# A change to a kernel

A Trainium2 kernel in raw Bass. Each change is traced through the code before it is run; then its result is given, and at the end why.

## The inputs

The reference program's inputs, by name, type and shape:

~~~text
L0_attn_hidden_states: float32 [4, 256, 512]
L0_attn_Wqkv: float32 [512, 544]
L0_attn_Wo: float32 [512, 512]
L0_ffn_router_w: float32 [512, 16]
L0_ffn_router_b: float32 [16]
L0_ffn_router_bias: float32 [16]
L0_ffn_ew1: float32 [16, 512, 128]
L0_ffn_eb1: float32 [16, 128]
L0_ffn_ew2: float32 [16, 512, 128]
L0_ffn_eb2: float32 [16, 128]
L0_ffn_ew3: float32 [16, 128, 512]
L0_ffn_eb3: float32 [16, 512]
L0_ffn_sw1: float32 [512, 256]
L0_ffn_sb1: float32 [256]
L0_ffn_sw2: float32 [512, 256]
L0_ffn_sb2: float32 [256]
L0_ffn_sw3: float32 [256, 512]
L0_ffn_sb3: float32 [512]
~~~

## The kernel

This version passes the check below. Parts that the changes do not touch are left out, as marked.

~~~python
from contextlib import ExitStack
import numpy as np
import concourse.bass as bass
from concourse import mybir
from concourse.alu_op_type import AluOpType as ALU
F32 = mybir.dt.float32
BF16 = mybir.dt.bfloat16
I32 = mybir.dt.int32
U32 = mybir.dt.uint32
ACT = mybir.ActivationFunctionType
AX_X = mybir.AxisListType.X
ds = bass.ds
P = 128
BATCH, SEQ, DIM = 4, 256, 512
TOKENS = BATCH * SEQ
NT = TOKENS // P
KC = DIM // P
E, GROUPS, INTER = 16, 4, 128
SHARED = 256
CHOICES = 2
JOBS = CHOICES * TOKENS // P + E - 1
JOBS_LEAST = CHOICES * TOKENS // P
ROWS_Y = CHOICES * TOKENS
EG = 4
FIRST = 6
AHEAD = 2
LEAD = 5
LAST = LEAD
BIASED = 3
DVE_TURNED = (5, 7)
EARLY = 2
JP = 32
HEADS, HD = 32, 16
QT = SEQ // P
NEG = -1e30
EPS = 1e-5
QPART = (0, 0, 0, 1, 1, 2)
KPART = (0, 1, 2, 0, 1, 0)
STEP = 16
STEPS = P // STEP - 1
SPREAD = len(QPART)
R_REST = SPREAD * HD
R_MAX = R_REST + 6 + QT * STEPS
ROWS = R_MAX + 3
GPART = (0, 0, 0, 1, 1, 2)
EPART = (0, 1, 2, 0, 1, 0)
GROWS = len(GPART) * (E + 1)
C_ID, C_IOTA, C_PIDX, C_ROW, C_PART, C_END = 0, 128, 256, 257, 273, 275
B_UP, B_ONE, B_ID, B_MASK, B_END = 0, 128, 256, 384, 512
def bf16_parts(a):
    parts, rest = [], a.astype(np.float64)
    for _ in range(3):
        bits = rest.astype(np.float32).view(np.uint32)
        bits = (bits + 0x7FFF + ((bits >> 16) & 1)) & np.uint32(0xFFFF0000)
        part = bits.astype(np.uint32).view(np.float32)
        parts.append(part)
        rest = rest - part
    return np.stack(parts)
def shape_constants():
    i = np.arange(P)
# ... lines 61 to 76 left out
    rows_q = np.concatenate([
        np.broadcast_to(bf16_parts(slopes)[:, :, None], (3, HEADS, SEQ)),
        bf16_parts(-slopes[:, None] * pos[None, :])])
    at = np.arange(SEQ)
    steps = [(t, n) for t in range(QT) for n in range(1, STEPS + 1)]
    step_q = np.stack([np.where((at // P == t) & (at % P // STEP < n), NEG, 0.0) for t, n in steps])
    step_k = np.stack([(at // P == t) & (at % P // STEP == n) for t, n in steps])
    rows_q = np.concatenate([rows_q, np.broadcast_to(step_q[:, None, :], (len(steps), HEADS, SEQ))]).astype(np.float32)
    rows_k = np.concatenate([np.tile(pos, (3, 1)), np.ones((3, SEQ)), step_k, np.ones((3, SEQ))])
    rows_k = np.repeat(rows_k[:, None, :], BATCH, 1).astype(np.float32)
    return {"const_f": const_f, "const_b": const_b, "rows_q": np.ascontiguousarray(rows_q), "rows_k": rows_k}
def build(nc, x_in, wqkv_in, wo_in, rw_in, rb_in, rbias_in, ew1, eb1, ew2, eb2, ew3, eb3,
          sw1, sb1, sw2, sb2, sw3, sb3, const_f, const_b, rows_q, rows_k, out):
    with ExitStack() as ctx:
        def sb(name, shape, dt=F32):
            return ctx.enter_context(nc.sbuf_tensor(name, shape, dt))
        sems = {}
        def sem(name):
            if name not in sems:
                sems[name] = ctx.enter_context(nc.semaphore(name))
            return sems[name]
        xn_dram = nc.dram_tensor("xn_dram", (TOKENS, DIM), F32).ap()
        y_dram = nc.dram_tensor("y_dram", (ROWS_Y, DIM), F32).ap()
        q_dram = nc.dram_tensor("q_dram", (BATCH, 3, DIM, SEQ), BF16).ap()
        k_dram = nc.dram_tensor("k_dram", (BATCH, HD, len(KPART), SEQ), BF16).ap()
        m_dram = nc.dram_tensor("m_dram", (2, 3, QT * HEADS, P), BF16).ap()
# ... lines 103 to 134 left out
        WORDS = 16912
        arena = sb("arena", [P, WORDS])
        used = {"ffn": 0, "att": 0}
        def view(kind, shape, dt=F32, at=None):
            n = int(np.prod(shape[1:]))
            words = n if dt != BF16 else (n + 1) // 2
            if at is None:
                at = used[kind]
                used[kind] += words
                assert used[kind] <= WORDS, (kind, used[kind])
            v = arena[0:shape[0], at:at + words]
            if dt != F32:
                v = v.bitcast(dt)
            if len(shape) == 2:
                return v
            names = "abcd"[:len(shape) - 1]
            return v.rearrange(f"p ({' '.join(names)}) -> p {' '.join(names)}",
                               **{c: s for c, s in zip(names, shape[1:])})
        xn = view("ffn", [P, NT, DIM])
        yg = view("ffn", [P, NT, CHOICES, DIM], at=0)
        xnT = view("ffn", [P, NT, KC, P])
        sg = view("ffn", [P, 2, SHARED])
# ... lines 157 to 167 left out
        xgT = view("ffn", [P, 2, KC, P])
        onehot_p = view("ffn", [P, CHOICES * NT, P], BF16, at=xg_at)
        onehot_j = view("ffn", [P, CHOICES * NT, 2, JP], BF16, at=xg_at + CHOICES * NT * P // 2)
        jcmp = view("ffn", [E, JP, E], at=xg_at + CHOICES * NT * P // 2 + CHOICES * NT * JP)
        ysb = view("ffn", [P, 3, DIM])
        lgT = view("ffn", [P, 2 * P])
# ... lines 174 to 199 left out
        ebj = view("ffn", [P, 2, JP])
        jex = view("ffn", [1, JP], I32)
        jm = view("ffn", [1, 1], I32)
        later = view("ffn", [1, E // EG - 1])
        need = view("ffn", [1, E // EG - 1], I32)
# ... lines 205 to 214 left out
        vv = view("att", [P, BATCH, QT, 32])
        kp = view("att", [HD, 3, SEQ], BF16, at=aT_at)
        kvT = view("att", [2 * HD, SEQ])
        used["att"] = max(used["att"], early)
# ... lines 219 to 223 left out
        pr = view("att", [P, 2, 2, 3 * 2 * P])
        xaT = (xaT0, view("att", [P, KC, SEQ], at=pr_at))
        rb = view("att", [P, 2, SEQ], at=pr_at + KC * SEQ)
        qp = view("att", [P, 3, KC, SEQ], BF16, at=pr_at + 2 * 3 * 2 * P)
        def pr_blocks(par, pair):
            return pr[:, par, pair, :].rearrange("p (n h q) -> p n h q", n=3, h=2)
        ps = ctx.enter_context(nc.psum_tensor("ps", [P, 8, 512], F32))
        PS_GU, PS_HT, PS_Y, PS_XT, PS_MISC = 0, 2, 3, 5, 7
# ... lines 232 to 235 left out
        PS_ST, PS_S, PS_O, PS_A = 0, 4, 6, 7
        def z_bank(t):
            return PS_HT if t == 7 else PS_Y + t % 2
        def bc(ap, shape):
            return ap.to_broadcast(shape)
        e3f = xgT[0:GROWS, 0].rearrange("p c q -> p (c q)")
        e3t = xgT[0:GROWS, 1].rearrange("p c q -> p (c q)")
        block = ctx.enter_context(nc.Block())
        LN = ((range(0, NT // 2), range(NT // 2, NT)), tuple(range(QT * b, QT * (b + 1)) for b in range(BATCH)))
        ITEMS = (0, 1, None, 2, 3)
        K_RUNS = ((0, 3), (3, 2), (5, 1))
        FIRST_COUNTS = ((1, 2),) * 8 + ((2, 2),) * 2
        def first_heads(b, n):
            i = len(ITEMS) * (b - 2) + n
            at = sum(c for counts in FIRST_COUNTS[:i] for c in counts)
            half = at + FIRST_COUNTS[i][0]
            return range(at, half), range(half, half + FIRST_COUNTS[i][1])
        def xa_bank(b, t):
            return PS_S + t if b < 2 else PS_S
        def m_bank(b, half):
            return PS_S if (b, half) == (0, 0) else PS_A
        def at_bank(b, t):
            return PS_O if b + 1 == BATCH and t == 1 else PS_A
        Q_INS = (16 * (len(QPART) + 1), 16 * len(QPART))
        def experts_in(eng, e, part):
            w = (ew1, ew2)[part]
            eng.dma_start(w12[:, e:e + EG, :, part * INTER:(part + 1) * INTER].rearrange("p e c f -> p (e c) f"),
                          w[e:e + EG].rearrange("e (c p) f -> p (e c) f", p=P)).then_inc(sem(f"ew_in{e // EG}"), 16)
        def k_rows(eng, b):
            eng.dma_start(kT[0:R_REST, b], k_dram[b].rearrange("d r t -> (d r) t")).then_inc(sem(f"q_in{b % 2}0"), 16)
        def ffn_sp(f):
# ... lines 267 to 278 left out
            if f == 0:
                nc.sync.dma_start(wkv, wqkv_in[:, DIM:].rearrange("(c p) n -> p c n", p=P)).then_inc(sem("wqkv_in"), 16)
            nc.sync.wait_ge(sem("jex"), f + 1)
            rest = nc.sync.value_load(jm[:], min_val=JOBS_LEAST // 2 - AHEAD, max_val=JOBS // 2 - AHEAD)
            outs = nc.sync.to_reg(16 * rest + 32)
            nc.sync.wait_ge(sem(f"y_out{f}_1"), outs)
            nc.sync.wait_ge(sem(f"y_out{f}_0"), outs)
            nc.sync.wait_ge(sem("y_end"), 16 * (f + 1))
            def y_rows(tiles):
                for t in tiles:
                    nc.sync.dma_start(yg[:, t], y_dram.rearrange("(c n) d -> n c d", c=CHOICES)[t * P:(t + 1) * P]).then_inc(sem(f"yg{t}"), 16)
# ... lines 290 to 299 left out
        def att_sp():
            sp = nc.sync
            def outs(b, items=range(len(ITEMS))):
                for n in items:
                    c = ITEMS[n]
                    sp.wait_ge(sem("parts"), len(ITEMS) * b + n + 1)
                    if c is None:
                        for at, count in K_RUNS:
                            sp.dma_start(k_dram[b, :, at:at + count], kp[:, 0:count]).then_inc(sem("k_out"), 16)
                    else:
                        sp.dma_start(q_dram[b, :, c * P:(c + 1) * P, :].rearrange("k p t -> p k t"), qp[:, :, c, :]).then_inc(sem(f"q_out{c}"), 16)
# ... lines 311 to 323 left out
            def m_rows(b, half):
                p = b % 2
                heads = slice(half * HEADS // 2, (half + 1) * HEADS // 2)
                rows = [slice(q * HEADS + heads.start, q * HEADS + heads.stop) for q in range(QT)]
                sp.wait_ge(sem("m_parts"), 2 * b + half + 1)
                for q in range(QT):
                    sp.dma_start(m_dram[p, :, rows[q], :].rearrange("k r q -> r k q"), mp[rows[q]]).then_inc(sem("m_out"), 16)
                sp.wait_ge(sem("m_out"), 32 * (2 * b + half + 1))
                for q in range(QT):
                    sp.dma_start(qside[R_MAX:ROWS, p, heads, q * P:(q + 1) * P], m_dram[p, :, rows[q], :]).then_inc(sem(f"m_in{half}"), 16)
# ... lines 334 to 358 left out
                sp.dma_start(x[:, n:n + 2, :], x_in[n * P:(n + 2) * P, :].rearrange("(t p) d -> p t d", p=P)).then_inc(sem(f"x_in{n // 2}"), 16)
            sp.wait_ge(sem("pool_set"), 1)
            sp.dma_start(rw[:, :, 0:E], rw_in.rearrange("(c p) e -> p c e", p=P)).then_inc(sem("small_in"), 16)
            sp.dma_start(rbc[:, 0, :], rb_in.partition_broadcast(P)).then_inc(sem("small_in"), 16)
            sp.dma_start(rbc[:, 1, :], rbias_in.partition_broadcast(P)).then_inc(sem("small_in"), 16)
            sp.dma_start(shb[:, 0, :], sb1.rearrange("(c p) -> p c", p=P), allow_slow_non_contiguous=True).then_inc(sem("shb_in"), 16)
            sp.dma_start(shb[:, 1, :], sb2.rearrange("(c p) -> p c", p=P), allow_slow_non_contiguous=True).then_inc(sem("shb_in"), 16)
            for n in range(len(EPART)):
                sp.dma_start(e3f[n * E:(n + 1) * E, :], eb3).then_inc(sem("e3_in"), 16)
            sp.dma_start(e3f[len(EPART) * E:, :], sb3.partition_broadcast(len(EPART))).then_inc(sem("e3_in"), 16)
            sp.dma_start(eb[:, 0:INTER], eb1).then_inc(sem("bias_in"), 16)
            sp.dma_start(eb[:, INTER:], eb2).then_inc(sem("bias_in"), 16)
            experts_in(sp, 0, 1)
            ffn_sp(0)
            att_sp()
            ffn_sp(1)
            for t in range(NT):
                sp.wait_ge(sem("comb"), NT + t + 1)
                sp.dma_start(out[t * P:(t + 1) * P, :], x[:, t, :]).then_inc(sem("stored"), 16)
            sp.wait_ge(sem("stored"), 16 * NT)
        def bias_parts():
            pool = nc.gpsimd
            pool.wait_ge(sem("e3_in"), 16 * (len(EPART) + 1))
            pool.wait_ge(sem("cf_in"), 16)
            done = [0]
            def link(ins):
                done[0] += 1
                ins.then_inc(sem("e3"), 1)
                pool.wait_ge(sem("e3"), done[0])
            for n in range(2):
                link(pool.tensor_copy(e3x[:], e3f))
                link(pool.tensor_scalar(e3t, e3x[:], cf[0:GROWS, C_PART + n:C_PART + n + 1], None, ALU.mult))
                link(pool.tensor_tensor(e3f, e3f, e3t, ALU.subtract))
            link(pool.tensor_copy(e3x[:], e3f))
        def gate_parts(f):
            pool = nc.gpsimd
            done = [4 * f]
            def link(ins):
                done[0] += 1
                ins.then_inc(sem("gparts"), 1)
                pool.wait_ge(sem("gparts"), done[0])
            def part(n, count=1):
                return gparts[:, :, n * E:(n + count) * E].rearrange("p t (n e) -> p t n e", e=E)
            pool.wait_ge(sem("gate"), f + 1)
            for n in range(len(GPART)):
                pool.memset(gparts[:, :, len(GPART) * E + n], 1.0 if GPART[n] == 0 else 0.0)
            link(pool.tensor_copy(part(0, 3), bc(gate[:, :, None, :], [P, NT, 3, E])))
            link(pool.tensor_tensor(grest[:], gate[:], part(0)[:, :, 0, :], ALU.subtract))
            link(pool.tensor_copy(part(3, 2), bc(grest[:, :, None, :], [P, NT, 2, E])))
            link(pool.tensor_tensor(part(5)[:, :, 0, :], grest[:], part(3)[:, :, 0, :], ALU.subtract))
        def ln_rstd(f, n):
            nc.gpsimd.wait_ge(sem("var"), 2 * f + n + 1)
            at = slice(LN[f][n][0], LN[f][n][-1] + 1)
            nc.gpsimd.tensor_tensor(rstd[:, at], varE[:, at], neghalf[:, at], ALU.pow).then_inc(sem("rstd"), 1)
        def ffn_pool(f):
            pool = nc.gpsimd
            if f == 0:
                ln_rstd(0, 0)
                ln_rstd(0, 1)
                bias_parts()
            gate_parts(f)
            pool.wait_ge(sem("jex"), f + 1)
            rest = pool.value_load(jm[:], min_val=JOBS_LEAST // 2 - AHEAD, max_val=JOBS // 2 - AHEAD)
            pool.wait_ge(sem("xn_out"), 16 * NT * f + 16 * NT)
            pool.wait_ge(sem("list"), f + 1)
            def gather(j):
                if j >= 4:
                    pool.wait_ge(sem(f"xgt{f}"), j - 3 if j < 6 else j - 1)
                place, n = (xg_first[:, j - 2, :], j) if j in (2, 3) else (xg[:, j % 2, :], j % 2)
                pool.indirect_dma_start(place, None, xn_dram,
                                        bass.IndirectOffsetOnAxis(ap=listu[:, j:j + 1], axis=0)).then_inc(sem(f"xg{f}_{n}"), 16)
            def scatter(rows, buf, done):
                pool.indirect_dma_start(y_dram, bass.IndirectOffsetOnAxis(ap=rows, axis=0), ysb[:, buf, :], None,
                                        bounds_check=ROWS_Y - 1, oob_is_err=False).then_inc(sem(done), 16)
            def scatter_known(j):
                pool.wait_ge(sem(f"y_sb{f}"), j + 1)
                scatter(rowu[:, j:j + 1], j % 2, f"y_out{f}_{j % 2}")
            for j in range(LEAD):
                gather(j)
            for j in range(LEAD, JOBS_LEAST + 1):
                gather(j)
                scatter_known(j - LEAD)
            for i in range(JOBS_LEAST // 2 + 1, JOBS // 2 + 1):
                with pool.If_lt(pool.to_reg(i - 1 - AHEAD), pool.to_reg(rest)):
                    for j in (2 * i - 1, 2 * i):
                        gather(j)
                        scatter_known(j - LEAD)
            last = [pool.to_reg(2 * rest + k + 1) for k in range(LAST)]
            for k, done in enumerate(last):
                pool.wait_ge(sem("rowl"), f + 1)
                pool.wait_ge(sem(f"y_sb{f}"), done)
                par = k % 2
                if k == LAST - 1:
                    scatter(rowl[:, k:k + 1], 2, "y_end")
                else:
                    scatter(rowl[:, k:k + 1], par, f"y_out{f}_{par}")
        def att_rstd(b):
            nc.gpsimd.wait_ge(sem("a_var"), b + 1)
            nc.gpsimd.tensor_tensor(rstd[:, 2 * b:2 * b + 2], varE[:, 2 * b:2 * b + 2], neghalf[:, 0:2], ALU.pow).then_inc(sem("a_rstd"), 1)
        def att_pool():
            pool = nc.gpsimd
            def parts(b, n):
                c, i = ITEMS[n], len(ITEMS) * b + n
                r, low = (rb[:, i % 2], qp[:, :, c, :]) if c is not None else (rb[0:HD, i % 2], kp)
                pool.wait_ge(sem("rest"), i + 1)
                pool.tensor_copy(low[:, 1, :], r).then_inc(sem("part"), 1)
                pool.wait_ge(sem("part"), i + 1)
                pool.tensor_tensor(low[:, 2, :], r, low[:, 1, :], ALU.subtract).then_inc(sem("parts"), 1)
            att_rstd(0)
            att_rstd(1)
            pool.wait_ge(sem("comb"), NT // 2)
            pool.dma_start(qside[R_REST:R_MAX, 0], rows_q).then_inc(sem("rows_in"), 16)
            pool.dma_start(kT[R_REST:ROWS], rows_k).then_inc(sem("rows_in"), 16)
            for n in range(4):
                parts(0, n)
            att_rstd(2)
            parts(0, 4)
            for n in range(2):
                parts(1, n)
            att_rstd(3)
            parts(1, 2)
            pool.wait_ge(sem("comb"), NT)
            for n in range(3, len(ITEMS)):
# ... lines 482 to 485 left out
                    parts(b, n)
            def later_zero(n):
                for pair in range(2):
                    pool.wait_ge(sem("exp"), 2 * n + pair + 1)
                    diagonal = pr_blocks(n % 2, pair)[:, 0:3:2]
                    pool.affine_select(diagonal, diagonal, [[0, 2], [0, 2], [1, P]], ALU.is_ge, 0.0,
                                       base=0, channel_multiplier=-1).then_inc(sem("sel"), 1)
            for b in range(BATCH):
                for q in range(HEADS // 4):
                    later_zero(8 * b + q)
                    if q == 1 and b >= 2:
                        ln_rstd(1, b - 2)
            ln_rstd(1, 2)
            ln_rstd(1, 3)
        @block.gpsimd
        def _(pool):
            pool.memset(rw[:], 0.0).then_inc(sem("pool_set"), 1)
            pool.dma_start(cb[:], const_b).then_inc(sem("cb_in"), 16)
            pool.memset(neghalf[:], -0.5).then_inc(sem("pool_set"), 1)
            for g in range(1, E // EG):
                pool.memset(mark[:, g:g + 1], 0.0).then_inc(sem(f"ew_in{g}"), 1)
            pool.wait_ge(sem("pool_set"), 2)
            ffn_pool(0)
            att_pool()
            ffn_pool(1)
        def xn_bank(f, t):
            return (PS_XT if f == 0 else PS_S) + t % 2
        def xnT_copy(f, t):
            nc.scalar.wait_ge(sem("xt"), NT * f + t + 1)
            if f == 0 and t > DVE_TURNED[0]:
                nc.scalar.wait_ge(sem("xnT"), t)
            nc.scalar.copy(xnT[:, t].rearrange("p c q -> p (c q)"), ps[:, xn_bank(f, t), :]).then_inc(sem("xnT"), 1)
        def ffn_act(f):
            act = nc.scalar
            def shared_silu(t):
                act.wait_ge(sem("s_gu"), NT * f + t + 1)
                if f == 0 and t == 0:
                    act.wait_ge(sem("shb_in"), 32)
                act.activation(sg[:, t % 2, :], ps[:, PS_GU + t % 2, 0:SHARED], ACT.Silu, bias=shb[:, 0, t % 2:t % 2 + 1]).then_inc(sem("s_silu"), 1)
            if f == 1:
                shared_silu(0)
            for t in range(NT) if f == 0 else LN[1][-1]:
                if f == 1 or t not in DVE_TURNED:
                    xnT_copy(f, t)
            if f == 1:
                shared_silu(1)
            act.wait_ge(sem("lt"), f + 1)
            act.copy(lgT[:], ps[:, PS_XT, 0:2 * P]).then_inc(sem("lgT"), 1)
            act.wait_ge(sem("lg"), f + 1)
            act.activation(t16[:].rearrange("p t e -> p (t e)"), lg[:].rearrange("p t e -> p (t e)"), ACT.Exp).then_inc(sem("rexp"), 1)
            def shared(first, last):
                for t in range(first, last):
                    if t == 4 + f:
                        for n in range(2):
                            act.wait_ge(sem("gt"), 2 * f + n + 1)
                            act.copy(gateT[:, 4 * n:4 * n + 4, :].rearrange("e t q -> e (t q)"), ps[0:GROWS, PS_XT + n, :]).then_inc(sem("gateT"), 1)
                    if not (f == 1 and t < EARLY):
                        shared_silu(t)
            def expert(j):
                return act.value_load(jex[0:1, ds(j, 1)], min_val=0, max_val=E - 1)
            shared(0, FIRST - 1)
            act.wait_ge(sem("jex"), f + 1)
            rest = act.value_load(jm[:], min_val=JOBS_LEAST // 2 - AHEAD, max_val=JOBS // 2 - AHEAD)
            first = [expert(j) for j in range(3)]
            if f == 0:
                act.wait_ge(sem("need"), 1)
                counts = [act.value_load(need[0:1, g - 1:g], min_val=1, max_val=49) for g in range(1, E // EG)]
            shared(FIRST - 1, FIRST)
            if f == 0:
                act.wait_ge(sem("ew_in0"), 48)
                for g in range(1, E // EG):
                    act.wait_ge(sem(f"ew_in{g}"), counts[g - 1])
            def gather_copy(j, par):
                act.wait_ge(sem(f"xgt{f}"), j + 1)
                act.copy(xgT[:, par].rearrange("p c q -> p (c q)"), ps[:, PS_XT + par, :]).then_inc(sem(f"xgT{f}"), 1)
            def silu(j, par):
                act.wait_ge(sem(f"gu{f}"), j + 1)
                act.activation(sg[:, par, 0:INTER], ps[:, PS_GU + par, 0:P], ACT.Silu, bias=ebj[:, 0, ds(j, 1)]).then_inc(sem(f"silu{f}"), 1)
            def weights_copy(j, par, e):
                if not (type(j) is int and j < 2):
                    act.wait_ge(sem(f"gu{f}"), j - 1)
                act.copy(wj[:, par].rearrange("p c f -> p (c f)"), w12[:, ds(e, 1)].rearrange("p a c f -> p (a c f)")).then_inc(sem(f"wj{f}"), 1)
            weights_copy(0, 0, first[0])
            weights_copy(1, 1, first[1])
            act.wait_ge(sem("job_bias"), f + 1)
            act.copy(ebj[:].rearrange("p n j -> p (n j)"), ps[:, PS_HT, 0:2 * JP]).then_inc(sem("ebj"), 1)
            gather_copy(0, 0)
            gather_copy(1, 1)
            act.wait_ge(sem("ebj"), f + 1)
            silu(0, 0)
            gather_copy(2, 0)
            weights_copy(2, 0, first[2])
            if f == 0:
                for g in range(1, E // EG):
                    act.wait_ge(sem(f"ew_in{g}"), 49)
            with act.Fori(0, rest + 1) as i:
                e3 = expert(2 * i + 3)
                silu(2 * i + 1, 1)
                gather_copy(2 * i + 3, 1)
                weights_copy(2 * i + 3, 1, e3)
                e4 = expert(2 * i + 4)
                silu(2 * i + 2, 0)
                gather_copy(2 * i + 4, 0)
                weights_copy(2 * i + 4, 0, e4)
            silu(2 * rest + 3, 1)
            silu(2 * rest + 4, 0)
            shared(FIRST, NT)
        def att_act():
            act = nc.scalar
            def xa_copy(b, tiles):
                if b >= 2:
                    act.wait_ge(sem("a_q"), KC * (b - 1))
                    act.wait_ge(sem("a_k"), b - 1)
                for t in tiles:
                    act.wait_ge(sem("a_xt"), QT * b + t + 1)
                    act.copy(xaT[b % 2][:, :, t * P:(t + 1) * P],
                             ps[:, xa_bank(b, t), :].rearrange("p (c q) -> p c q", c=KC)).then_inc(sem("a_xaT"), 1)
            def item(b, n):
                c = ITEMS[n]
                if c is None:
                    act.wait_ge(sem("a_k"), b + 1)
                    if b >= 1:
                        act.wait_ge(sem("k_out"), 16 * len(K_RUNS) * b)
                        act.wait_ge(sem("a_v"), b)
                    act.mul(kp[:, 0, :], ps[0:HD, PS_A, 0:SEQ], HD ** -0.5)
                    act.copy(kvT[:], ps[0:2 * HD, PS_A, 0:SEQ]).then_inc(sem("kvT"), 1)
                else:
                    act.wait_ge(sem("a_q"), KC * b + c + 1)
                    if b >= 1:
                        act.wait_ge(sem(f"q_out{c}"), 16 * b)
                    act.copy(qp[:, 0, c, :], ps[:, PS_ST + c, 0:SEQ]).then_inc(sem("q1"), 1)
            def outputs(n):
                act.wait_ge(sem("pv"), n + 1)
                if n >= 1:
                    act.wait_ge(sem("ot"), n)
                act.copy(oT[:], ps[:, PS_O, 0:SEQ]).then_inc(sem("oT"), 1)
            def turned(b, t):
                act.wait_ge(sem("a_at"), QT * b + t + 1)
                act.copy(aT[t].rearrange("p c q -> p (c q)"), ps[:, at_bank(b, t), :]).then_inc(sem("a_aT"), 1)
# ... lines 625 to 676 left out
        def ln_sums(tiles):
            dve = nc.vector
            dve.wait_ge(sem(f"x_in{tiles[0] // 2}"), 16)
            for t in tiles:
                ins = dve.bn_stats(st[:, t, :], x[:, t, :])
            if tiles[-1] in (LN[0][0][-1], LN[0][1][-1]):
                ins.then_inc(sem("ln"), 1)
        def ln_stats(f, n):
# ... lines 685 to 693 left out
            dve.wait_ge(sem("ln"), 2 * n + 2 if f == 0 else 5 + n)
            at = slice(tiles[0], tiles[-1] + 1)
            dve.tensor_scalar(varE[:, at], mv[:, at, 1], EPS, None, ALU.add).then_inc(sem("var"), 1)
        def ln_rows(f, t):
            dve = nc.vector
            dve.wait_ge(sem("rstd"), 2 * f + 1 + [t in tiles for tiles in LN[f]].index(True))
            dve.tensor_scalar(xn[:, t, :], x[:, t, :], mv[:, t, 0:1], rstd[:, t:t + 1],
                              ALU.subtract, ALU.mult).then_inc(sem("xn"), 1)
        def ffn_dve(f):
# ... lines 703 to 705 left out
            def link(ins):
                count[0] += 1
                ins.then_inc(chain, 1)
                dve.wait_ge(chain, count[0])
            def shared_h(t):
                dve.wait_ge(sem("s_silu"), NT * f + t + 1)
                if f == 0 and t == 0:
                    dve.wait_ge(sem("shb_in"), 32)
                if t >= 4:
                    dve.wait_ge(sem("s_z"), NT * f + 2 * (t // 2) - 2)
                dve.scalar_tensor_tensor(out=hidden[t // 2 % 2][:, t % 2, :], in0=ps[:, PS_GU + t % 2, SHARED:],
                                         scalar=shb[:, 1, t % 2:t % 2 + 1], in1=sg[:, t % 2, :],
                                         op0=ALU.add, op1=ALU.mult).then_inc(sem("s_h"), 1)
# ... lines 719 to 733 left out
            else:
                ln_stats(1, BATCH - 1)
                for t in LN[1][-1]:
                    ln_rows(1, t)
                shared_h(0)
                shared_h(1)
            def logits():
                if f == 0:
                    dve.wait_ge(sem("cf_in"), 16)
                    dve.wait_ge(sem("small_in"), 48)
                dve.wait_ge(sem("logit"), f + 1)
                link(dve.tensor_tensor(lg[:].rearrange("p (j c) e -> p j c e", c=2), ps_logit,
                                       bc(rbc[:, 0:1, None, :], [P, NT // 2, 2, E]), ALU.add))
                link(dve.tensor_reduce(red[:], lg[:], AX_X, ALU.max))
                dve.tensor_tensor(lg[:], lg[:], bc(red[:, :, None], [P, NT, E]), ALU.subtract).then_inc(sem("lg"), 1)
            def scores():
                dve.wait_ge(sem("rexp"), f + 1)
                link(dve.tensor_reduce(red[:], t16[:], AX_X, ALU.add))
                link(dve.reciprocal(red[:], red[:]))
                link(dve.tensor_tensor(t16[:], t16[:], bc(red[:, :, None], [P, NT, E]), ALU.mult))
                link(dve.tensor_tensor(sc[:], t16[:], bc(rbc[:, 1:2, :], [P, NT, E]), ALU.add))
            def groups(between):
                link(dve.memset(gm8[:], -3e38))
                link(dve.tensor_reduce(gm8[:, :, 0:GROUPS], sc[:].rearrange("p t (g j) -> p t g j", g=GROUPS), AX_X, ALU.max))
                for t in range(NT):
                    ins = dve.max(gtop[:, t, :], gm8[:, t, :])
                link(ins)
                for t in range(NT):
                    ins = dve.max_index(gidx[:, t, :], gtop[:, t, :], gm8[:, t, :])
                link(ins)
                between()
                link(dve.tensor_copy(idxf[:], gidx[:, :, 0:2]))
                iota4 = bc(iota[:, None, 0:GROUPS], [P, NT, GROUPS])
                dve.tensor_tensor(keep[:], iota4, bc(idxf[:, :, 0:1], [P, NT, GROUPS]), ALU.is_equal)
                link(dve.tensor_tensor(keep2[:], iota4, bc(idxf[:, :, 1:2], [P, NT, GROUPS]), ALU.is_equal))
                link(dve.tensor_tensor(keep[:], keep[:], keep2[:], ALU.add))
                link(dve.tensor_scalar(keep[:], keep[:], -NEG, NEG, ALU.mult, ALU.add))
                link(dve.tensor_tensor(t16[:].rearrange("p t (g j) -> p t g j", g=GROUPS),
                                       sc[:].rearrange("p t (g j) -> p t g j", g=GROUPS),
                                       bc(keep[:, :, :, None], [P, NT, GROUPS, E // GROUPS]), ALU.add))
            def experts():
                for t in range(NT):
                    ins = dve.max(etop[:, t, :], t16[:, t, :])
                link(ins)
                for t in range(NT):
                    ins = dve.max_index(eidx[:, t, :], etop[:, t, :], t16[:, t, :])
                link(ins)
                link(dve.tensor_copy(idxf[:], eidx[:, :, 0:2]))
                dve.tensor_scalar(hv[:], etop[:, :, 0:CHOICES], 0.5, None, ALU.mult)
                iota16 = bc(iota[:, None, 0:E], [P, NT, E])
                dve.tensor_tensor(oh[:, 0], iota16, bc(idxf[:, :, 0:1], [P, NT, E]), ALU.is_equal)
                link(dve.tensor_tensor(oh[:, 1], iota16, bc(idxf[:, :, 1:2], [P, NT, E]), ALU.is_equal))
                dve.tensor_tensor(taken[:], oh[:, 0], oh[:, 1], ALU.add).then_inc(sem("taken"), 1)
            def gates():
                dve.tensor_tensor(t16[:], oh[:, 1], bc(etop[:, :, 1:2], [P, NT, E]), ALU.mult)
                link(dve.tensor_tensor(lg[:], oh[:, 0], bc(etop[:, :, 0:1], [P, NT, E]), ALU.mult))
                dve.tensor_tensor(gate[:], lg[:], t16[:], ALU.add).then_inc(sem("gate"), 1)
            def weights_needed():
                link(dve.tensor_tensor(later[:], iota[0:1, EG:E:EG], bc(jexf[0:1, 2:3], [1, E // EG - 1]), ALU.is_le))
                dve.tensor_scalar(need[:], later[:], 48.0, 1.0, ALU.mult, ALU.add).then_inc(sem("need"), 1)
            def slots(between):
                dve.wait_ge(sem("rank"), f + 1)
                if f == 0:
                    dve.wait_ge(sem("e3"), 7)
                link(dve.tensor_scalar(cnti[:], ps_count, float(P - 1), None, ALU.add))
                link(dve.tensor_scalar(cnti[:], cnti[:], P.bit_length() - 1, None, ALU.arith_shift_right))
                link(dve.tensor_copy(cnt[:, 0, :], cnti[:]))
                link(dve.tensor_copy(cnt[:, 1, :], cnti[:]))
                a, b, s = 1, 2, 1
                while s < E:
                    dve.tensor_copy(cnt[:, b, 0:s], cnt[:, a, 0:s])
                    link(dve.tensor_tensor(cnt[:, b, s:], cnt[:, a, s:], cnt[:, a, 0:E - s], ALU.add))
                    a, b, s = b, a, 2 * s
                end = cnt[0:1, a, :]
                link(dve.tensor_scalar(jm[:], end[:, E - 1:E], float(2 * AHEAD), None, ALU.subtract))
                link(dve.tensor_scalar(jm[:], jm[:], 1, None, ALU.arith_shift_right))
                if f == 0:
                    job_experts(a)
                    weights_needed()
                link(dve.tensor_tensor(cnt[:, 3, :], cnt[:, a, :], cnt[:, 0, :], ALU.subtract))
                link(dve.tensor_scalar(cnt[:, 3, :], cnt[:, 3, :], float(P), None, ALU.mult))
                link(dve.tensor_tensor(t16[:], ps_rank, bc(cnt[:, 3:4, :], [P, NT, E]), ALU.add))
                for c in range(CHOICES):
                    ins = dve.tensor_tensor(oh[:, c], oh[:, c], t16[:], ALU.mult)
                link(ins)
                link(dve.tensor_reduce(slot[:].rearrange("p c t -> p (c t)"), oh[:].rearrange("p c t e -> p (c t) e"), AX_X, ALU.add))
                link(dve.tensor_copy(sloti[:], slot[:]))
                si = sloti[:].rearrange("p c t -> p (c t)")
                dve.tensor_scalar(sji[:, 0, :], si, P.bit_length() - 1, None, ALU.arith_shift_right)
                link(dve.tensor_scalar(sji[:, 1, :], si, P - 1, None, ALU.bitwise_and))
                link(dve.tensor_copy(sjf[:], sji[:]))
                between()
                n = CHOICES * NT
                dve.tensor_tensor(onehot_p[:], bc(iota[:, None, :], [P, n, P]), bc(sjf[:, 1, :, None], [P, n, P]), ALU.is_equal)
                link(dve.tensor_tensor(onehot_j[:, :, 1, :], bc(iota[:, None, 0:JP], [P, n, JP]), bc(sjf[:, 0, :, None], [P, n, JP]), ALU.is_equal))
                link(dve.tensor_scalar(onehot_j[:, :, 0, :], onehot_j[:, :, 1, :], cf[:, C_PIDX:C_PIDX + 1], None, ALU.mult))
                dve.tensor_tensor(onehot_j[:, :, 1, :], onehot_j[:, :, 1, :], bc(cf[:, C_ROW:C_ROW + n, None], [P, n, JP]),
                                  ALU.mult).then_inc(sem("onehot"), 1)
                if f == 1:
                    job_experts(a)
            def job_experts(a):
                link(dve.tensor_tensor(jcmp[:], bc(cnt[0:E, a, None, :], [E, JP, E]), bc(iota[0:E, 0:JP, None], [E, JP, E]), ALU.is_le))
                link(dve.tensor_reduce(jexf[:], jcmp[:], AX_X, ALU.add))
                dve.tensor_scalar(jex[:], jexf[0:1, :], float(E - 1), None, ALU.min).then_inc(sem("jex"), 1)
            def token_list():
                dve.wait_ge(sem("listed"), f + 1)
                link(dve.tensor_copy(listf[:], ps_list[:, 0:JP]))
                link(dve.scalar_tensor_tensor(out=rowu[:], in0=ps_list[:, JP:], scalar=float(ROWS_Y), in1=listf[:], op0=ALU.add, op1=ALU.add))
                dve.tensor_scalar(listu[:], rowu[:], TOKENS - 1, None, ALU.bitwise_and).then_inc(sem("list"), 1)
            def jobs_of_experts():
                dve.tensor_scalar(of_job[:], jexf[:], cf[0:E, C_PIDX:C_PIDX + 1], None, ALU.is_equal).then_inc(sem("of_job"), 1)
            def shared_x(t):
                dve.wait_ge(sem("s_z"), NT * f + t + 1)
                dve.scalar_tensor_tensor(out=x[:, t, :], in0=ps[:, z_bank(t), :], scalar=0.5, in1=x[:, t, :],
                                         op0=ALU.mult, op1=ALU.add).then_inc(sem("s_x"), 1)
            def pairs_x(t):
                dve.wait_ge(sem(f"yg{t}"), 16 * (f + 1))
                if t < BIASED:
                    dve.wait_ge(sem("biased"), BIASED * f + t + 1)
                else:
                    dve.wait_ge(sem("s_x"), NT * f + t + 1)
                link(dve.scalar_tensor_tensor(out=x[:, t, :], in0=yg[:, t, 0, :], scalar=hv[:, t, 0:1], in1=x[:, t, :],
                                              op0=ALU.mult, op1=ALU.add))
                dve.scalar_tensor_tensor(out=x[:, t, :], in0=yg[:, t, 1, :], scalar=hv[:, t, 1:2], in1=x[:, t, :],
                                         op0=ALU.mult, op1=ALU.add).then_inc(sem("comb"), 1)
            def biases_x(t):
                dve.wait_ge(sem("c"), BIASED * f + t + 1)
                dve.wait_ge(sem("s_x"), NT * f + t + 1)
                dve.scalar_tensor_tensor(out=x[:, t, :], in0=ps[:, PS_XT + t % 2, :], scalar=0.5, in1=x[:, t, :],
                                         op0=ALU.mult, op1=ALU.add).then_inc(sem("biased"), 1)
            logits()
            scores()
            groups(lambda: None if f == 1 else shared_h(0))
            if f == 0:
                shared_h(1)
            experts()
            shared_h(2)
            if f == 1:
                shared_h(3)
            gates()
            shared_x(0)
            if f == 0:
                slots(lambda: (shared_h(3), shared_x(1)))
                shared_h(4)
            else:
                slots(lambda: (shared_h(4), shared_x(1), shared_x(2)))
                shared_h(5)
            token_list()
            jobs_of_experts()
            if f == 0:
                shared_x(2)
                shared_h(5)
            shared_x(3)
            biases_x(0)
            biases_x(1)
            biases_x(2)
            shared_x(4)
            def gated(j, par):
                dve.wait_ge(sem(f"silu{f}"), j + 1)
                dve.scalar_tensor_tensor(out=hj[:, par, :], in0=ps[:, PS_GU + par, P:2 * P], scalar=ebj[:, 1, ds(j, 1)], in1=sg[:, par, 0:P],
                                         op0=ALU.add, op1=ALU.mult).then_inc(sem(f"h{f}"), 1)
            def rows_out(j, par, first=False):
                dve.wait_ge(sem(f"y{f}"), j + 1)
                if not first:
                    dve.wait_ge(sem(f"y_out{f}_{par}"), first_stores(j, par))
                dve.tensor_copy(ysb[:, par, :], ps[:, PS_Y + par, :]).then_inc(sem(f"y_sb{f}"), 1)
            def last_rows_out(j, par):
                dve.wait_ge(sem(f"y{f}"), j + 1)
                dve.tensor_copy(ysb[:, 2, :], ps[:, PS_Y + par, :]).then_inc(sem(f"y_sb{f}"), 1)
            def first_stores(j, par):
                return 8 * (j - par)
            dve.wait_ge(sem("jex"), f + 1)
            rest = dve.value_load(jm[:], min_val=JOBS_LEAST // 2 - AHEAD, max_val=JOBS // 2 - AHEAD)
            dve.tensor_copy(rowl[:], rowu[:, ds(2 * rest, LAST)]).then_inc(sem("rowl"), 1)
            dve.wait_ge(sem("ebj"), f + 1)
            gated(0, 0)
            gated(1, 1)
            rows_out(0, 0, first=True)
            gated(2, 0)
            rows_out(1, 1, first=True)
            gated(3, 1)
            rows_out(2, 0)
            with dve.Fori(0, rest) as i:
                gated(2 * i + 4, 0)
                rows_out(2 * i + 3, 1)
                gated(2 * i + 5, 1)
                rows_out(2 * i + 4, 0)
            gated(2 * rest + 4, 0)
            rows_out(2 * rest + 3, 1)
            last_rows_out(2 * rest + 4, 0)
            shared_x(5)
            shared_h(6)
            if f == 1:
                for t in range(2):
                    pairs_x(t)
                shared_h(7)
                for t in range(2, 5):
                    pairs_x(t)
                shared_x(6)
                pairs_x(5)
                shared_x(7)
                pairs_x(6)
                pairs_x(7)
            return pairs_x, shared_h, shared_x
        chain_a = [0]
        def link_a(ins):
            chain_a[0] += 1
            ins.then_inc(sem("chain_a"), 1)
            nc.vector.wait_ge(sem("chain_a"), chain_a[0])
        def att_stats(b):
            dve = nc.vector
            dve.wait_ge(sem("comb"), 2 * b + 2)
            dve.bn_stats(st[:, 2 * b, :], x[:, 2 * b, :])
            link_a(dve.bn_stats(st[:, 2 * b + 1, :], x[:, 2 * b + 1, :]))
            dve.bn_aggr(mv[:, 2 * b, :], st[:, 2 * b, :])
            link_a(dve.bn_aggr(mv[:, 2 * b + 1, :], st[:, 2 * b + 1, :]))
            dve.tensor_scalar(varE[:, 2 * b:2 * b + 2], mv[:, 2 * b:2 * b + 2, 1], EPS, None, ALU.add).then_inc(sem("a_var"), 1)
        def att_norm(b):
            dve = nc.vector
            dve.wait_ge(sem("a_rstd"), b + 1)
            if b >= 2:
                dve.wait_ge(sem("a_xt"), QT * (b - 1))
            for q in range(QT):
                t = QT * b + q
                dve.tensor_scalar(xa[b % 2][:, q, :], x[:, t, :], mv[:, t, 0:1], rstd[:, t:t + 1],
                                  ALU.subtract, ALU.mult).then_inc(sem("a_xn"), 1)
        def att_dve(pairs_x, shared_h, shared_x):
            dve = nc.vector
            link = link_a
# ... lines 963 to 973 left out
            def values(b):
                dve.wait_ge(sem("a_v"), b + 1)
                dve.tensor_copy(vv[:, b, :, 0:HD], ps[:, PS_A, SEQ:SEQ + QT * 2 * HD].rearrange("p (t d) -> p t d", t=QT)[:, :, HD:]).then_inc(sem("v_in"), 1)
            def maxima(b, h, bank):
                dve.wait_ge(sem("s_done"), HEADS * b + h + 1)
                dve.tensor_reduce(m3[:, h:h + 1, :], ps[:, bank, 0:3 * P].rearrange("p (n k) -> p n k", n=3),
                                  AX_X, ALU.max).then_inc(sem("s_max"), 1)
            def maxima_signed(b, half):
                hs = slice(half * HEADS // 2, (half + 1) * HEADS // 2)
                dve.wait_ge(sem("s_max"), HEADS * b + hs.stop)
                link(dve.tensor_tensor(m3[:, hs, 1], m3[:, hs, 1], m3[:, hs, 2], ALU.max))
                dve.tensor_scalar(nm[:, 0, hs], m3[:, hs, 0], -1.0, None, ALU.mult)
                dve.tensor_scalar(nm[:, 1, hs], m3[:, hs, 1], -1.0, None, ALU.mult).then_inc(sem("m_nm"), 1)
# ... lines 987 to 996 left out
            def normalise(n):
                b, q = n // 8, n % 8
                o = ps[:, PS_A, 0:QT * P].rearrange("p (t h d) -> p t h d", t=QT, h=4)
                dve.wait_ge(sem("ot"), n + 1)
                dve.reciprocal(rec[:], o[:, :, :, HD]).then_inc(sem("a_rec"), 1)
                dve.wait_ge(sem("a_rec"), n + 1)
                dve.tensor_tensor(attn[b % 2][:, :, q * 4 * HD:(q + 1) * 4 * HD].rearrange("p t (h d) -> p t h d", h=4), o[:, :, :, 0:HD],
                                  bc(rec[:, :, :, None], [P, QT, 4, HD]), ALU.mult).then_inc(sem("normed"), 1)
            def residual(b, t):
                dve.wait_ge(sem("a_wo"), QT * b + t + 1)
                at = QT * b + t
                dve.tensor_tensor(x[:, at, :], ps[:, at_bank(b, t), :], x[:, at, :], ALU.add).then_inc(sem("att_x"), 1)
            def row_stats(b):
                for t in range(QT * b, QT * (b + 1)):
                    dve.wait_ge(sem("att_x"), t + 1)
                    dve.bn_stats(st[:, t, :], x[:, t, :]).then_inc(sem("stats"), 1)
            pairs_x(0)
            shared_h(7)
            pairs_x(1)
            att_stats(0)
            att_norm(0)
            shared_x(6)
            pairs_x(2)
            shared_x(7)
            pairs_x(3)
            att_stats(1)
# ... lines 1023 to 1098 left out
        def _(dve):
            att_dve(*ffn_dve(0))
            ffn_dve(1)
        def xn_turn(f, t):
            pe = nc.tensor
            pe.wait_ge(sem("xn"), NT * f + t + 1)
            if t >= 2:
                pe.wait_ge(sem("xnT"), NT * f + t - 1)
            for c in range(KC):
                ins = pe.transpose(ps[:, xn_bank(f, t), c * P:(c + 1) * P], xn[:, t, c * P:(c + 1) * P], ident)
            ins.then_inc(sem("xt"), 1)
# ... lines 1110 to 1121 left out
        def ffn_pe(f):
# ... lines 1123 to 1139 left out
            def logits():
                pe.wait_ge(sem("lgT"), f + 1)
                for t in range(2):
                    ins = pe.transpose(ps[:, PS_MISC, t * P:(t + 1) * P], lgT[:, t * P:(t + 1) * P], ident)
                ins.then_inc(sem("logit"), 1)
# ... lines 1145 to 1170 left out
            def listing():
                pe.wait_ge(sem("onehot"), f + 1)
                n = CHOICES * NT
                for k in range(n):
                    ins = pe.matmul(ps_list, onehot_p[:, k, :], onehot_j[:, k].rearrange("p a j -> p (a j)"),
                                    start=(k == 0), stop=(k == n - 1))
                ins.then_inc(sem("listed"), 1)
            def gates():
                pe.wait_ge(sem("gparts"), 4 * (f + 1))
                pe.wait_ge(sem("lgT"), f + 1)
                for t in range(NT):
                    ins = pe.matmul(ps[0:GROWS, PS_XT + t // 4, (t % 4) * P:(t % 4 + 1) * P], gparts[:, t, :], identb, start=True, stop=True)
                    if t % 4 == 3:
                        ins.then_inc(sem("gt"), 1)
            def biases(tiles):
                for t in tiles:
                    pe.wait_ge(sem("gateT"), 2 * f + 2)
                    if t >= 2:
                        pe.wait_ge(sem("biased"), BIASED * f + t - 1)
                    pe.matmul(ps[:, PS_XT + t % 2, :], gateT[:, t, :], e3x[:], start=True, stop=True).then_inc(sem("c"), 1)
            def job_biases():
                if f == 0:
                    pe.wait_ge(sem("bias_in"), 32)
                pe.wait_ge(sem("of_job"), f + 1)
                for n in range(2):
                    ins = pe.matmul(ps[:, PS_HT, n * JP:(n + 1) * JP], eb[:, n * INTER:(n + 1) * INTER], of_job[:], start=True, stop=True)
                ins.then_inc(sem("job_bias"), 1)
            for t in range(FIRST):
                if not (f == 1 and t < EARLY):
                    shared_up(f, t)
# ... lines 1201 to 1213 left out
            shared_down(4)
            pe.wait_ge(sem("jex"), f + 1)
            rest = pe.value_load(jm[:], min_val=JOBS_LEAST // 2 - AHEAD, max_val=JOBS // 2 - AHEAD)
            biases((2,))
            job_biases()
            def turn(j, par, n):
                first = type(j) is int and j in (2, 3)
                pe.wait_ge(sem(f"xg{f}_{j if first else par}"), n)
                rows = xg_first if first else xg
                for c in range(KC):
                    ins = pe.transpose(ps[:, PS_XT + par, c * P:(c + 1) * P], rows[:, par, c * P:(c + 1) * P], ident)
                ins.then_inc(sem(f"xgt{f}"), 1)
            def expert(j):
                return pe.value_load(jex[0:1, ds(j, 1)], min_val=0, max_val=E - 1)
            def up(j, par, before=None):
                pe.wait_ge(sem(f"xgT{f}"), j + 1)
# ... lines 1230 to 1237 left out
            def down(j, par, e, before=None):
                pe.wait_ge(sem(f"h{f}"), j + 1)
                if before is not None:
                    pe.wait_ge(sem(f"y_sb{f}"), before)
                pe.matmul(ps[:, PS_Y + par, :], hj[:, par, :], w3[:, ds(e, 1), :], start=True, stop=True).then_inc(sem(f"y{f}"), 1)
            pe.wait_ge(sem("biased"), BIASED * (f + 1))
            turn(0, 0, 16)
            turn(1, 1, 16)
            pe.wait_ge(sem("s_h"), NT * f + FIRST)
            up(0, 0)
            turn(2, 0, 16)
            up(1, 1)
            pe.wait_ge(sem("s_x"), NT * f + FIRST - 1)
            down(0, 0, expert(0))
            turn(3, 1, 16)
# ... lines 1253 to 1275 left out
            shared_down(6)
            return shared_down
        def att_pe(shared_down):
            pe = nc.tensor
            pe.wait_ge(sem("s_x"), NT - 2)
            def xa_turn(b, t):
                pe.wait_ge(sem("a_xn"), QT * b + t + 1)
                if b >= 1:
                    pe.wait_ge(sem("a_xaT"), QT * b + t if b >= 2 else QT)
                for c in range(KC):
                    ins = pe.transpose(ps[:, xa_bank(b, t), c * P:(c + 1) * P], xa[b % 2][:, t, c * P:(c + 1) * P], ident)
                ins.then_inc(sem("a_xt"), 1)
# ... lines 1288 to 1298 left out
            def kv_product(b, chunks=range(KC)):
                if 0 in chunks and b >= 1:
                    pe.wait_ge(sem("v_in"), b)
                for k in chunks:
                    ins = pe.matmul(ps[0:2 * HD, PS_A, 0:SEQ], wkv[:, k, :], xaT[b % 2][:, k, :], start=(k == 0), stop=(k == KC - 1))
                if KC - 1 in chunks:
                    ins.then_inc(sem("a_k"), 1)
            def v_turn(b):
                pe.wait_ge(sem("kvT"), b + 1)
                for q in range(QT):
                    ins = pe.transpose(ps[:, PS_A, SEQ + q * 2 * HD:SEQ + (q + 1) * 2 * HD], kvT[:, q * P:(q + 1) * P], cf[0:2 * HD, C_ID:C_ID + 2 * HD])
                ins.then_inc(sem("a_v"), 1)
# ... lines 1311 to 1347 left out
            def turn_back(n):
                pe.wait_ge(sem("oT"), n + 1)
                if n >= 1:
                    pe.wait_ge(sem("normed"), n)
                for q in range(QT):
                    ins = pe.transpose(ps[:, PS_A, q * P:(q + 1) * P], oT[:, q * P:(q + 1) * P], ident)
                ins.then_inc(sem("ot"), 1)
            def max_turn(b, half):
                pe.wait_ge(sem("m_nm"), 2 * b + half + 1)
                pe.transpose(ps[0:QT * HEADS, m_bank(b, half), 0:P], nm[:].rearrange("p t h -> p (t h)"), ident).then_inc(sem("m_t"), 1)
            def attn_turn(b, t):
                pe.wait_ge(sem("normed"), 8 * (b + 1))
                for c in range(KC):
                    ins = pe.transpose(ps[:, at_bank(b, t), c * P:(c + 1) * P], attn[b % 2][:, t, c * P:(c + 1) * P], ident)
                ins.then_inc(sem("a_at"), 1)
            def out_product(b, t):
                pe.wait_ge(sem("a_aT"), QT * b + t + 1)
                for c in range(KC):
                    ins = pe.matmul(ps[:, at_bank(b, t), :], aT[t][:, c, :], wo[:, c, :], start=(c == 0), stop=(c == KC - 1))
                ins.then_inc(sem("a_wo"), 1)
            def first_scores(heads):
                for h in heads:
                    if h == 0:
                        pe.wait_ge(sem("a_xaT"), QT * 2)
                        pe.wait_ge(sem("rows_in"), 32)
                    scores(0, h, PS_S + 1 + h % 2)
# ... lines 1374 to 1377 left out
            for b in range(BATCH):
                for n, c in enumerate(ITEMS):
                    product = (lambda chunks: kv_product(b, chunks)) if c is None else (lambda chunks: q_product(b, c, chunks))
                    if b < 2:
                        product(range(KC))
# ... lines 1383 to 1469 left out
        def _(pe):
            pe.wait_ge(sem("cf_in"), 16)
            att_pe(ffn_pe(0))
            ffn_pe(1)(NT - 1)
_INS = ['L0_attn_hidden_states', 'L0_attn_Wqkv', 'L0_attn_Wo', 'L0_ffn_router_w', 'L0_ffn_router_b', 'L0_ffn_router_bias',
        'L0_ffn_ew1', 'L0_ffn_eb1', 'L0_ffn_ew2', 'L0_ffn_eb2', 'L0_ffn_ew3', 'L0_ffn_eb3',
        'L0_ffn_sw1', 'L0_ffn_sb1', 'L0_ffn_sw2', 'L0_ffn_sb2', 'L0_ffn_sw3', 'L0_ffn_sb3']
def kernel(**inputs):
# ... lines 1478 to 1485 left out
    for name, a in named.items():
# ... lines 1487 to 1489 left out
        args.append(nc.dram_tensor(f"in_{name}_dram", a.shape, _mybir.dt.from_np(a.dtype), kind="ExternalInput").ap())
    args.append(nc.dram_tensor("out_0_dram", (TOKENS, DIM), _mybir.dt.float32, kind="ExternalOutput").ap())
    build(nc, *args)
    r = _run(nc, [arrays], core_ids=[0])
    return r.results[0]["out_0_dram"].reshape(BATCH, SEQ, DIM)
~~~

## The check

Each version is built for the chip and then run in the instruction-level simulator with its race detector on. The run must end, and the outputs must be finite and agree with the reference within bounds. A version can fail by a data race, a semaphore race, a deadlock, NaN or inf, wrong values, a read of memory that it has not written, or a refusal by the build. The simulator fills memory that was never written with NaN and refuses most reads of bytes that still belong to an earlier tile.

## Change 1, to the kernel above

~~~diff
--- before.py
+++ after.py
@@ -417,7 +417,7 @@
                 ln_rstd(0, 1)
                 bias_parts()
             gate_parts(f)
-            pool.wait_ge(sem("jex"), f + 1)
+            pool.wait_ge(sem("jm"), f + 1)
             rest = pool.value_load(jm[:], min_val=JOBS_LEAST // 2 - AHEAD, max_val=JOBS // 2 - AHEAD)
             pool.wait_ge(sem("xn_out"), 16 * NT * f + 16 * NT)
             pool.wait_ge(sem("list"), f + 1)
@@ -544,14 +544,16 @@
             def expert(j):
                 return act.value_load(jex[0:1, ds(j, 1)], min_val=0, max_val=E - 1)
             shared(0, FIRST - 1)
+            if f == 1:
+                shared(FIRST - 1, FIRST)
             act.wait_ge(sem("jex"), f + 1)
             rest = act.value_load(jm[:], min_val=JOBS_LEAST // 2 - AHEAD, max_val=JOBS // 2 - AHEAD)
             first = [expert(j) for j in range(3)]
             if f == 0:
                 act.wait_ge(sem("need"), 1)
                 counts = [act.value_load(need[0:1, g - 1:g], min_val=1, max_val=49) for g in range(1, E // EG)]
-            shared(FIRST - 1, FIRST)
-            if f == 0:
+            if f == 0:
+                shared(FIRST - 1, FIRST)
                 act.wait_ge(sem("ew_in0"), 48)
                 for g in range(1, E // EG):
                     act.wait_ge(sem(f"ew_in{g}"), counts[g - 1])
@@ -806,7 +808,7 @@
                     a, b, s = b, a, 2 * s
                 end = cnt[0:1, a, :]
                 link(dve.tensor_scalar(jm[:], end[:, E - 1:E], float(2 * AHEAD), None, ALU.subtract))
-                link(dve.tensor_scalar(jm[:], jm[:], 1, None, ALU.arith_shift_right))
+                dve.tensor_scalar(jm[:], jm[:], 1, None, ALU.arith_shift_right).then_inc(sem("jm"), 1)
                 if f == 0:
                     job_experts(a)
                     weights_needed()
@@ -829,8 +831,7 @@
                 link(dve.tensor_scalar(onehot_j[:, :, 0, :], onehot_j[:, :, 1, :], cf[:, C_PIDX:C_PIDX + 1], None, ALU.mult))
                 dve.tensor_tensor(onehot_j[:, :, 1, :], onehot_j[:, :, 1, :], bc(cf[:, C_ROW:C_ROW + n, None], [P, n, JP]),
                                   ALU.mult).then_inc(sem("onehot"), 1)
-                if f == 1:
-                    job_experts(a)
+                return a
             def job_experts(a):
                 link(dve.tensor_tensor(jcmp[:], bc(cnt[0:E, a, None, :], [E, JP, E]), bc(iota[0:E, 0:JP, None], [E, JP, E]), ALU.is_le))
                 link(dve.tensor_reduce(jexf[:], jcmp[:], AX_X, ALU.add))
@@ -876,9 +877,11 @@
                 slots(lambda: (shared_h(3), shared_x(1)))
                 shared_h(4)
             else:
-                slots(lambda: (shared_h(4), shared_x(1), shared_x(2)))
+                at = slots(lambda: (shared_h(4), shared_x(1), shared_x(2)))
                 shared_h(5)
             token_list()
+            if f == 1:
+                job_experts(at)
             jobs_of_experts()
             if f == 0:
                 shared_x(2)
~~~

### Trace

1. The hunks in order.
- Pool, `ffn_pool`: the wait before the `jm` load changes from `jex` to a new semaphore `jm`, target f + 1.
- ACT, `ffn_act`: for f = 1, `shared(FIRST - 1, FIRST)` moves ahead of the `jex` wait. For f = 0 it keeps its place inside the `if f == 0`.
- DVE, `slots`: the second write of `jm` leaves the chain and increments `jm`.
- DVE, end of `slots`: the f = 1 call of `job_experts(a)` goes and `return a` comes in.
- DVE, caller: for f = 1, `job_experts(at)` runs after `token_list()`. Touched: `jcmp`, `jexf`, `jex`.

2. The new semaphore. One DVE instruction per pass increments it: 1 after f = 0, 2 after f = 1. Pool waits for 1, then 2. No other printed line uses the name. Pool reads only `jm[:]` behind this wait, and the increment sits on the instruction that writes the final value. The first write, `end - 4`, is still linked, so the shift reads finished data. Pool's operand is covered.

3. SP, ACT, PE and DVE still load `jm` after `jex`. Does `jex` still cover `jm`, now that DVE no longer waits after the shift? The shift is issued earlier on DVE than the `jex` write. The Trainium skill's PSUM page calls the VectorE queue strict FIFO and says that engine-attached updates fire on completion. Between the two come two linked instructions (`jcmp`, then `jexf`) whose completions DVE waits for. The instructions straight after the shift do not read `jm`: for f = 0 it is `jcmp` from `cnt`, for f = 1 `cnt[:, 3, :]` from `cnt`. Same-engine read-after-write, where the VectorE page warns of stale data, therefore does not arise at the dropped link. The chain count rises with each `link` call, so one link less shifts no target.

4. The f = 1 write of `jm` against f = 0 loads. Every f = 0 load lies before that engine's expert work. DVE reaches f = 1 only after f = 0's results passed through `comb` and attention. The write has not moved earlier, so this is covered.

5. The argument `a`. In `slots`, (a, b, s) goes (1, 2, 1), (2, 1, 2), (1, 2, 4), (2, 1, 8), ending with a = 1. The later write goes to `cnt[:, 3, :]`; nothing printed writes `cnt[:, 1]` before `job_experts(at)`. `jobs_of_experts` reads `jexf` after the linked reduction. `f == 0` drops the returned value and still calls `job_experts` within `slots`.

6. Deadlock on ACT and DVE for f = 1. DVE's order is now `slots`, `shared_h(5)`, `token_list`, `job_experts`. `shared_h(5)` waits `s_silu` >= 8 + 6 = 14. With ACT's old order, `silu` 5 would stand behind `jex` >= 2, which DVE would give only after `shared_h(5)`: a cycle. The second hunk closes it: ACT runs `shared(5, 6)` before its `jex` wait. At t = 5 = 4 + f this also waits `gt` >= 3 and 4. `gt` comes from PE's `gates`, which needs `gparts` >= 8, and Pool's `gate_parts(1)` stands before the `jm` wait. It needs `gate` >= 2, which DVE raises before `slots`.

7. Deadlock on PE for f = 1. Now `jex` = 2 needs `listed` = 2. Does PE list before its `jex` wait? The call of `listing()` is left out. The printed tail is `shared_down(4)`, the `jex` wait, the load, `biases((2,))`, `job_biases()`. `job_biases` waits `of_job`, which DVE raises after `token_list`, itself after `listed`. In the passing code listing therefore precedes `job_biases`; none of the printed lines between the `jex` wait and it call listing, so it lies before the wait. `biases` waits `gateT` >= 4, given by ACT's moved block, now earlier. No cycle is seen.

8. Data for the earlier ACT block. `shared_silu(5)` reads bank PS_GU + 1 behind `s_gu` and writes `sg[:, 1, :]`, last read by `shared_h(3)`. PE's refill condition is in `shared_up`, left out. DVE runs `shared_h(3)` for f = 1 before `gates()`, and `gt` >= 3 depends on `gate` = 2 through Pool and PE, so `silu` 5 follows `shared_h(3)` anyway. The `gateT` copies read PS_XT banks only behind `gt`; for f = 0 the same copies already run at t = 4, ahead of `jex`.

9. The riskiest place: for f = 1, Pool no longer waits for `jex`, and `list` now comes before `jcmp` is written. Can a gather overwrite `jcmp`? Sizes in words: `onehot_p` is 16 * 128 / 2 = 1024, from `xg_at`; `onehot_j` is 16 * 2 * 32 / 2 = 512, from 1024; `jcmp` is 32 * 16 = 512, from 1536 to 2048. `xg` with two rows of 512 covers 0 to 1024 if it begins at `xg_at`. `onehot_p` there is read by listing, which ends before `list`; gathers 0 and 1 are ordered.

10. What lies from 1536 to 2048? It is either `xg_first[:, 1]`, the target of gather 3, or `xgT[:, 1]`. The placement is in a gap. Printed evidence: `slots` has `if f == 0: dve.wait_ge(sem("e3"), 7)`. That waits for Pool to finish with `e3f` and `e3t`, which are `xgT[:, 0]` and `xgT[:, 1]`. `slots` uses no expert biases by name, so the wait makes sense if `onehot_j` and `jcmp` cover `xgT`. The sum fits exactly: `xg` 1024 words, then `xgT` 2 * 4 * 128 = 1024, together 2048. Were `xg_first` there, the wait would have no visible purpose.

11. With `jcmp` in `xgT[:, 1]`, its next writer is ACT's `gather_copy(1, 1)`. For f = 1 ACT passes `act.wait_ge(sem("jex"), f + 1)` first, and `jex` follows the linked reduction that reads `jcmp`. `onehot_j` in `xgT[:, 0]` was consumed before `listed`. PE reads `xgT` only after `xgT1` increments. Pool gathers touch `xg` and `xg_first`, so the early gathers are clear on this layout.

12. Remaining users. SP waits for `jex` and then for the stores, which now simply come later. DVE's `rowl` copy still stands after its own `jex` wait, and Pool's last scatters wait `rowl`. `listu` and `rowu` are complete when `list` rises. No shape or storage grows; the only growth is one semaphore.

13. Weighing. The reordering is matched by the ACT move that breaks the new cycle of step 6. The riskiest access is the f = 1 `jcmp` write after `list`; the ACT `jex` wait closes it if `jcmp` lies on `xgT`, as the `e3` wait indicates. The residual danger is a data race of gather 3 with `jcmp` if `xg_first` lies there instead. The forecast is a pass.

Verdict before the run: it passes the check (chance of passing: 78 in 100).

### Result

The version passed the check. It also gave the right result on a Trainium2 chip.

## Why change 1 passed

A near version deadlocked:

~~~text
DeadlockException: Deadlock detected!
simulate(): machine quiescent with 40 timeline(s) still parked — deadlock:
  core 0 I-1932: parked on SemWait { wait: SyncWait { sync_type: semaphore, id: 116, ant_name: Some("jex"), wait_mode: sem_ge_imm, wait_value: Some(2), wait_reg: None }, receive_overhead_ns: 4 }
  core 0 I-317: parked on SemWait { wait: SyncWait { sync_type: semaphore, id: 116, ant_name: Some("jex"), wait_mode: sem_ge_imm, wait_value: Some(2), wait_reg: None }, receive_overhead_ns: 0 }
[cut]
~~~

From that version to this one:

~~~diff
--- before.py
+++ after.py
@@ -418,5 +418,5 @@
                 bias_parts()
             gate_parts(f)
-            pool.wait_ge(sem("jex"), f + 1)
+            pool.wait_ge(sem("jm"), f + 1)
             rest = pool.value_load(jm[:], min_val=JOBS_LEAST // 2 - AHEAD, max_val=JOBS // 2 - AHEAD)
             pool.wait_ge(sem("xn_out"), 16 * NT * f + 16 * NT)
@@ -545,4 +545,6 @@
                 return act.value_load(jex[0:1, ds(j, 1)], min_val=0, max_val=E - 1)
             shared(0, FIRST - 1)
+            if f == 1:
+                shared(FIRST - 1, FIRST)
             act.wait_ge(sem("jex"), f + 1)
             rest = act.value_load(jm[:], min_val=JOBS_LEAST // 2 - AHEAD, max_val=JOBS // 2 - AHEAD)
@@ -551,6 +553,6 @@
                 act.wait_ge(sem("need"), 1)
                 counts = [act.value_load(need[0:1, g - 1:g], min_val=1, max_val=49) for g in range(1, E // EG)]
-            shared(FIRST - 1, FIRST)
-            if f == 0:
+            if f == 0:
+                shared(FIRST - 1, FIRST)
                 act.wait_ge(sem("ew_in0"), 48)
                 for g in range(1, E // EG):
@@ -807,5 +809,5 @@
                 end = cnt[0:1, a, :]
                 link(dve.tensor_scalar(jm[:], end[:, E - 1:E], float(2 * AHEAD), None, ALU.subtract))
-                link(dve.tensor_scalar(jm[:], jm[:], 1, None, ALU.arith_shift_right))
+                dve.tensor_scalar(jm[:], jm[:], 1, None, ALU.arith_shift_right).then_inc(sem("jm"), 1)
                 if f == 0:
                     job_experts(a)
~~~

The rule comes from the code: two queues must not each wait for an increment that the other issues later.

Moving the f = 1 `job_experts` behind `token_list()` also puts the `jex` increment behind `shared_h(5)`, which waits `s_silu` >= 8 + 6 = 14. That fourteenth increment is ACT's `shared_silu(5)`. The version holds because ACT now runs

`if f == 1: shared(FIRST - 1, FIRST)`

before `act.wait_ge(sem("jex"), f + 1)`.

The near version keeps `shared(FIRST - 1, FIRST)` after that wait. ACT then waits for `jex` = 2 while DVE waits for `s_silu` = 14, a closed cycle. Its message shows I-1932 and I-317 parked on `jex` with wait_value 2. The engines are not named; ACT is likely one of them, and SP, PE and Pool have the same wait there. DVE's own wait is not among the lines shown; it follows from the code.

The kernel before the change has the same ACT order, but there `slots` calls `job_experts(a)` before `shared_h(5)`.

The Pool wait on `jm` is not what breaks the cycle: Pool's `gate_parts` comes before it, and neither `shared_h(5)` nor `token_list` waits for Pool's gathers. The near order with only the ACT lines moved was not run.

The trace in hindsight. The forecast was right. Step 6 decided it: it found the cycle of `shared_h(5)` on 14 against `jex` on 2, and named the ACT move as what closes it; the near run agrees. Recounted: a ends at 1, `jcmp` spans words 1536 to 2048 from `xg_at`, `e3` reaches 7. Steps 9 to 11 place `jcmp` on `xgT` by inference, since the places of `xg` and `xg_first` are left out; the result reports no race of gather 3. Step 3's claim that one `link` less shifts no target also rests on the left-out start of `count`; the pass settles it. Step 7 infers where listing is called, and the body of PE's `shared_down` is unseen; the run ended without a hang.

To carry over. When an increment is moved later on one queue, list every wait it now stands behind, and check that the engine serving each of them does not first wait for the moved increment.
